# A change to a kernel

A Trainium2 kernel in raw Bass for eight cores. Each change is traced through the code before it is run; then its result is given, and at the end why.

## The inputs

From the reference program:

~~~python
kernel_name = 'mk_seq_postln_d1_jaxref_2048_2bb85c'
def setup_inputs(seed: int = 0):
    np.random.seed(seed)
    _w = jnp.asarray
    def _L0_attn_setup():
        import jax, jax.numpy as jnp
        import numpy as np
        DIM = 2048
        B, T = (8, 2048)
        def _layernorm(x, g, b, eps=1e-05):
            m = jnp.mean(x, axis=-1, keepdims=True)
            v = jnp.mean(jnp.square(x - m), axis=-1, keepdims=True)
            return (x - m) / jnp.sqrt(v + eps) * g + b
        def _shift(x):
            return jnp.pad(x[:, :-1, :], ((0, 0), (1, 0), (0, 0)))
        key = jax.random.key(seed)
        ks = jax.random.split(key, 16)
        d = DIM
        s = 0.02
        inp = {'x': jax.random.normal(ks[0], (B, T, d), dtype=jnp.float32), 'ln1_g': jnp.ones((d,), jnp.float32), 'ln1_b': jnp.zeros((d,), jnp.float32), 'ln2_g': jnp.ones((d,), jnp.float32), 'ln2_b': jnp.zeros((d,), jnp.float32), 'tm_w': jnp.zeros((d,), jnp.float32), 'tm_u': jnp.zeros((d,), jnp.float32), 'tm_mu_r': jax.random.uniform(ks[1], (d,), jnp.float32), 'tm_mu_k': jax.random.uniform(ks[2], (d,), jnp.float32), 'tm_mu_v': jax.random.uniform(ks[3], (d,), jnp.float32), 'tm_Wr': jax.random.normal(ks[4], (d, d), jnp.float32) * s, 'tm_Wk': jax.random.normal(ks[5], (d, d), jnp.float32) * s, 'tm_Wv': jax.random.normal(ks[6], (d, d), jnp.float32) * s, 'tm_Wout': jax.random.normal(ks[7], (d, d), jnp.float32) * s, 'cm_mu_r': jax.random.uniform(ks[8], (d,), jnp.float32), 'cm_mu_k': jax.random.uniform(ks[9], (d,), jnp.float32), 'cm_Wr': jax.random.normal(ks[10], (d, d), jnp.float32) * s, 'cm_Wk': jax.random.normal(ks[11], (d, d), jnp.float32) * s, 'cm_Wv': jax.random.normal(ks[12], (d, d), jnp.float32) * s}
        return inp
    _L0_attn_in = _L0_attn_setup()
    def _L0_ffn_setup():
        import jax, jax.numpy as jnp
        import numpy as np
        B, S, D_IN, D_OUT = (4, 2048, 2048, 2048)
        EPS = 1e-10
        key = jax.random.key(seed)
        kx, kw, kb = jax.random.split(key, 3)
        x = jax.random.normal(kx, (B, S, D_IN), dtype=jnp.float32)
        weight = jax.random.normal(kw, (D_OUT, D_IN), dtype=jnp.float32) * 0.02
        bias = jax.random.normal(kb, (D_OUT,), dtype=jnp.float32) * 0.02
        return {'x': x, 'weight': weight, 'bias': bias}
    _L0_ffn_in = _L0_ffn_setup()
    _d = {
        "L0_attn_x": _L0_attn_in["x"],
        "L0_attn_ln1_g": _L0_attn_in["ln1_g"],
        "L0_attn_ln1_b": _L0_attn_in["ln1_b"],
        "L0_attn_ln2_g": _L0_attn_in["ln2_g"],
        "L0_attn_ln2_b": _L0_attn_in["ln2_b"],
        "L0_attn_tm_w": _L0_attn_in["tm_w"],
        "L0_attn_tm_u": _L0_attn_in["tm_u"],
        "L0_attn_tm_mu_r": _L0_attn_in["tm_mu_r"],
        "L0_attn_tm_mu_k": _L0_attn_in["tm_mu_k"],
        "L0_attn_tm_mu_v": _L0_attn_in["tm_mu_v"],
        "L0_attn_tm_Wr": _L0_attn_in["tm_Wr"],
        "L0_attn_tm_Wk": _L0_attn_in["tm_Wk"],
        "L0_attn_tm_Wv": _L0_attn_in["tm_Wv"],
        "L0_attn_tm_Wout": _L0_attn_in["tm_Wout"],
        "L0_attn_cm_mu_r": _L0_attn_in["cm_mu_r"],
        "L0_attn_cm_mu_k": _L0_attn_in["cm_mu_k"],
        "L0_attn_cm_Wr": _L0_attn_in["cm_Wr"],
        "L0_attn_cm_Wk": _L0_attn_in["cm_Wk"],
        "L0_attn_cm_Wv": _L0_attn_in["cm_Wv"],
        "L0_ffn_weight": _L0_ffn_in["weight"],
        "L0_ffn_bias": _L0_ffn_in["bias"],
    }
    _x0 = _d["L0_attn_x"]
    _d["L0_attn_x"] = jax.random.normal(jax.random.fold_in(jax.random.key(seed), 1), (4, 2048, 2048), dtype=_x0.dtype)
    del _x0
    return _d
~~~

## The kernel

This version passes the check below. Parts that the changes do not touch are left out, as marked.

~~~python
import math
import numpy as np
import concourse.bass as bass
import concourse.mybir as mybir
# ... lines 5 to 10 stand in the diff
D = 2048
CH = 16
# ... lines 13 to 22 stand in the diff
V_G1, V_B1, V_G2, V_B2, V_U, V_MU, V_CMU, V_FB, V_MASK = 0, 1, 2, 3, 4, 5, 8, 10, 11
def _f32(x):
    return np.float32(x)
def unit_order():
    head = [("r", 0), ("k", 0), ("v", 0), ("r", 1), ("k", 1), ("v", 1), ("r", 2)]
    order = [(w, s, b) for b in range(3) for w, s in head]
    for s in range(2, SL):
# ... lines 30 to 40 left out
ORDER = unit_order()
U = {key: i for i, key in enumerate(ORDER)}
ON_ACT = ("r", "k", "ck", "cr")
def eviction_counts():
    act, dve, counts = 0, 0, {}
    for key in ORDER:
        if key[0] in ON_ACT:
            act += 1
            counts[key] = act
        else:
            dve += 1
# ... lines 52 to 77 stand in the diff
    holder = {}
    for i, key in enumerate(keys):
        j = slots[i]
        count[j] = count.get(j, 0) + 1
        use.append(16 * count[j])
        prev.append(last_unit[holder[j]] + 1 if j in holder else 0)
        holder[j] = key
    return keys, slots, use, prev
LOADS, SLOT, LANDED, FREE_AT = load_plan()
LOAD = {key: i for i, key in enumerate(LOADS)}
# ... lines 88 to 98 left out
def lo_of(stage, b):
    if b:
        return 0
    return 1 if stage in ("r", "k", "v", "o") else 2
def build_program():
    nc = bass.Bass("TRN2", target_bir_lowering=False)
    xB = nc.dram_tensor("xB", [3, 128, CH, XP], F32, kind="ExternalInput").ap()
    wt = {w: nc.dram_tensor(f"wt_{w}", [SL, 128, CH, 128], F32, kind="ExternalInput").ap()
# ... lines 107 to 142 stand in the diff
    be = at("be", [128, 2, 344], F32, o_); o_ += 2752
    ones = at("ones", [128, 128], F32, o_); o_ += 512
    vec = at("vec", [128, 12, CH], F32, o_); o_ += 768
    ush = at("ush", [128, CH], F32, o_); o_ += 64
    absacc = at("absacc", [128, 32], F32, o_); o_ += 128
    absacc1 = at("absacc1", [128, 1], F32, o_); o_ += 32
    theta = at("theta", [128, 1], F32, o_); o_ += 32
    scale_t = at("scale_t", [128, 1], F32, o_); o_ += 32
# ... lines 151 to 156 left out
    fx1 = at("fx1", [128, 3, 2], F32, o_); o_ += 32
    fx2 = at("fx2", [128, 3, 2], F32, o_); o_ += 32
# ... lines 159 to 163 left out
    ps = [nc.alloc_psum_tensor(f"ps{i}", [128, 512], F32) for i in range(8)]
    P_SUM, P_SQ = 6, 7
    def sem(name):
        return nc.alloc_semaphore(name)
    s_vec, s_ones, s_con = sem("s_vec"), sem("s_ones"), sem("s_con")
    s_sx = [sem(f"s_sx{i}") for i in range(8)]
    s_xa = [sem(f"s_xa{i}") for i in range(4)]
    s_xp = [sem(f"s_xp{i}") for i in range(8)]
    s_w = [sem(f"s_w{i}") for i in range(16)]
    s_mm, s_ea, s_ed = sem("s_mm"), sem("s_ea"), sem("s_ed")
    s_sq1, s_st1, s_st = sem("s_sq1"), sem("s_st1"), sem("s_st")
    s_msq, s_var, s_rs, s_ab = sem("s_msq"), sem("s_var"), sem("s_rs"), sem("s_ab")
    s_ln = sem("s_ln")
    s_y, s_z = sem("s_y"), sem("s_z")
    s_a1, s_l1, s_fix1, s_fx = sem("s_a1"), sem("s_l1"), sem("s_fix1"), sem("s_fx")
    s_v1 = sem("s_v1")
    s_ff = [sem("s_ff0"), sem("s_ff1")]
    s_abs, s_thm, s_th, s_scr = sem("s_abs"), sem("s_thm"), sem("s_th"), sem("s_scr")
    s_tern = sem("s_tern")
# ... lines 183 to 195 stand in the diff
        return x4h[s0 // 8][:, b, s0 % 8:s0 % 8 + n, :]
    def x4c(b, s):
        return x4h[s // 8][:, b, s % 8, :]
    def bcast(row, n, c0, c1_):
        return row[:, c0:c1_].unsqueeze(1).to_broadcast([128, n, c1_ - c0])
# ... lines 201 to 210 left out
    def z_count(n):
        return 8 * (n + 1) if n < 3 else 24 + 4 * (n - 2)
    def ln_cols(n):
        if n < 3:
# ... lines 215 to 220 stand in the diff
            if n >= 1:
                e.wait_ge(s_st1, 16 * (n - 1) + 2 * (g + 1))
            e.dma_start(out=sx[:, g, :, :], in_=xB[n, :, 2 * g:2 * g + 2, :]).then_inc(s_sx[g], 16)
        def load_xa(n, g):
            q = 8 * n + g
            if q >= 4:
                e.wait_ge(s_l1, 6 * (q - 3))
                if q - 4 < 8:
                    e.wait_ge(s_fix1, q - 3)
            e.dma_start(out=xa[:, q % 4, :, :], in_=xB[n, :, 2 * g:2 * g + 2, :]).then_inc(s_xa[q % 4], 16)
# ... lines 231 to 248 left out
        for h in range(32):
            if h >= 2:
                e.wait_ge(s_abs, h - 1)
            e.dma_start(out=ff_dst(h), in_=half(h)).then_inc(s_ff[h % 2], 16)
        e.wait_ge(s_abs, 32)
        def tern_load(t):
            if t >= 2:
                e.wait_ge(s_tern, t - 1)
# ... lines 257 to 299 stand in the diff
        def load(i):
# ... lines 301 to 316 stand in the diff
        done = 0
        for cst, mu, nj, gi, bi in ((c1, V_MU, 3, V_G1, V_B1), (c2, V_CMU, 2, V_G2, V_B2)):
            g_bc = vec[:, gi:gi + 1, :].to_broadcast([128, nj, CH])
            b_bc = vec[:, bi:bi + 1, :].to_broadcast([128, nj, CH])
# ... lines 321 to 330 left out
        for g in range(8):
            kk = slice(2 * g, 2 * g + 2)
# ... lines 333 to 335 left out
            if g >= 1:
                e.wait_ge(s_fix1, g)
            e.tensor_mul(fx1[:, :, :], zc, c1["mug"][:, :, kk]).then_inc(s_fx, 1)
            e.tensor_mul(fx2[:, :, :], zq, c1["ng"][:, :, kk]).then_inc(s_fx, 1)
            e.wait_ge(s_fx, f + 1)
            e.tensor_add(fx1[:, :, :], fx1[:, :, :], c1["mub"][:, :, kk]).then_inc(s_fx, 1)
            e.wait_ge(s_fx, f + 2)
            e.tensor_add(fx2[:, :, :], fx2[:, :, :], c1["nb"][:, :, kk]).then_inc(s_fx, 1)
            e.wait_ge(s_fx, f + 4)
            e.tensor_scalar(fx2[:, :, :], fx2[:, :, :], vec[:, V_MASK, 0:1], None, ALU.mult).then_inc(s_fx, 1)
# ... lines 346 to 352 stand in the diff
            i += 1
        def fix2(j, out, gate, value, done_sem, f):
# ... lines 355 to 363 left out
            e.tensor_scalar(gx2[:, :], gx2[:, :], vec[:, V_MASK, 0:1], None, ALU.mult).then_inc(s_gx, 1)
# ... lines 365 to 367 left out
        e.wait_ge(s_z, z_count(3))
        e.tensor_copy(zs[:, :, :], X[:, 0, 1:17, 2:4]).then_inc(s_zs, 1)
# ... lines 370 to 381 left out
    def tensor_prog(e):
        def ln1_stats(n):
            e.wait_ge(s_ab, n)
            for g in range(8):
                q = 8 * n + g
                e.wait_ge(s_sx[g], 16 * (n + 1))
                for c in range(2):
                    mm = e.matmul(ps[P_SUM][:, 0:343], ones[:, :], sx[:, g, c, 0:343],
                                  start=(g == 0 and c == 0), stop=(g == 7 and c == 1))
                mm.then_inc(s_st1, 1)
                e.wait_ge(s_sq1, q + 1)
                for c in range(2):
                    mm = e.matmul(ps[P_SQ][:, 0:343], ones[:, :], sqt[:, q % 2, c, 0:343],
                                  start=(g == 0 and c == 0), stop=(g == 7 and c == 1))
# ... lines 396 to 401 stand in the diff
                     start=True, stop=True).then_inc(s_st, 1)
            e.wait_ge(s_sf, 2 * (n - 3) + 2)
            e.matmul(ps[P_SQ][:, c0:343], ones[:, :], S2[S_SET[n]][:, 0, c0:343],
                     start=True, stop=True).then_inc(s_st, 1)
        def unit(w, s, b):
            key = (w, s, b)
# ... lines 408 to 416 stand in the diff
            if w == "o" and first:
                e.wait_ge(s_ed, EV[("v", 15, b)])
            if w == "cr" and first:
# ... lines 420 to 422 left out
            if w == "cv" and first:
                e.wait_ge(s_ea, EV[("ck", 15, b)])
            if w == "ck" and first and b == 0:
                e.wait_ge(s_fk, 1)
            for k in range(CH):
                if w == "r" and first:
                    if b == 0 and k % 2 == 0:
                        e.wait_ge(s_fix1, k // 2 + 1)
                    elif b:
# ... lines 432 to 434 left out
                if w == "ck" and first and b:
                    e.wait_ge(s_lk, 16 * b + k + 1)
# ... lines 437 to 443 stand in the diff
                    rhs = Xh[:, b, k + 1, W + lo:2 * W]
                else:
                    rhs = Xh[:, b, k, lo:W]
                mm = e.matmul(bank(key)[:, lo:W], lhs[:, k, :], rhs,
                              start=(k == 0), stop=(k == CH - 1))
            mm.then_inc(s_mm, 1)
        e.wait_ge(s_ones, 1)
        ln1_stats(0)
        ln1_stats(1)
        for i, key in enumerate(ORDER):
# ... lines 454 to 480 stand in the diff
        def square1(n, g):
            q = 8 * n + g
            e.wait_ge(s_sx[g], 16 * (n + 1))
            if q >= 2:
                e.wait_ge(s_st1, 2 * (q - 1))
            e.activation(sqt[:, q % 2, :, 0:343], sx[:, g, :, 0:343], AF.Square).then_inc(s_sq1, 1)
        def math(n):
            c0, c1_ = ln_cols(n)
            a, bt = al[:, n % 2, c0:c1_], be[:, n % 2, c0:c1_]
            wait_sum(e, n)
            if n >= 2:
                e.wait_ge(s_z, z_count(n - 2))
            e.activation(bt, ps[P_SUM][:, c0:c1_], AF.Square).then_inc(s_msq, 1)
            e.wait_ge(s_var, n + 1)
            e.activation(a, a, AF.Ln, bias=_f32(EPS_LN)).then_inc(s_ln, 1)
            e.wait_ge(s_ln, n + 1)
            e.activation(a, a, AF.Exp, bias=_f32(0.0), scale=_f32(-0.5)).then_inc(s_rs, 1)
# ... lines 498 to 510 left out
        def evict(w, s, b):
            key = (w, s, b)
            lo = lo_of(w, b)
            e.wait_ge(s_mm, U[key] + 1)
            if w in ("r", "k") and s >= 1:
                e.wait_ge(s_ed, EV[("v", s - 1, b)])
            if w == "cr" and s >= 1:
                e.wait_ge(s_ed, EV[("cv", s - 1, b)])
            if w == "k":
                e.activation(s_t[:, b, lo:W], bank(key)[:, lo:W], AF.Sigmoid,
                             bias=ush[:, s:s + 1]).then_inc(s_ea, 1)
            elif w in ("r", "cr"):
                e.activation(r_t[:, b, lo:W], bank(key)[:, lo:W], AF.Sigmoid).then_inc(s_ea, 1)
            else:
                i = U[key] - U[("ck", 0, 0)]
                e.activation(tmp[:, i % 2, lo:W], bank(key)[:, lo:W], AF.Relu).then_inc(s_rl, 1)
                e.wait_ge(s_rl, i + 1)
                e.wait_ge(s_lr, 16 * b + s + 1)
                if b == 0 and s == 0:
                    e.wait_ge(s_zs, 1)
                e.activation(Xh[:, b, s + 1, W + lo:2 * W], tmp[:, i % 2, lo:W],
                             AF.Square).then_inc(s_ea, 1)
        def square(n, p, src, last):
            lo = ln_cols(n)[0] - 1
            e.wait_ge(s_ed, EV[last])
            if p == 0:
                if n in S_PREV:
                    e.wait_ge(s_st, 2 * (S_PREV[n] - 2))
                dst = S2[S_SET[n]]
            else:
                f = FOLD[(n, p)]
                if f >= 2:
                    e.wait_ge(s_fQ, f - 1)
# ... lines 544 to 555 stand in the diff
                         scale=c2["mug"][:, j, k:k + 1]).then_inc(s_a2, 1)
# ... lines 557 to 565 stand in the diff
            square1(0, g)
        math(0)
# ... lines 568 to 571 left out
        math(1)
        e.wait_ge(s_ones, 2)
        for n in (1, 2):
            b = n - 1
            for g in range(8):
# ... lines 577 to 587 left out
                elif g == 6:
                    evict("r", 2, b)
            if n == 1:
                math(2)
        for key in (("r", 0), ("k", 0), ("r", 1), ("k", 1), ("r", 2)):
            evict(*key, 2)
        for s in range(2, SL):
            for w in "rk":
# ... lines 596 to 643 stand in the diff
                if s % 2 == 0 and s >= 2:
                    square3(b, s - 1)
        for b in range(3):
            for s in range(SL - TAIL, SL):
# ... lines 648 to 654 stand in the diff
                for k in range(16):
# ... lines 656 to 667 stand in the diff
                    x3(2, 2 * (s - 8) + 1)
        math(11)
    def vector_prog(e):
        def math(n):
            c0, c1_ = ln_cols(n)
            a, bt = al[:, n % 2, c0:c1_], be[:, n % 2, c0:c1_]
            wait_sq(e, n)
            e.wait_ge(s_msq, n + 1)
            e.scalar_tensor_tensor(a, bt, -1.0, ps[P_SQ][:, c0:c1_], ALU.mult,
                                   ALU.add).then_inc(s_var, 1)
            e.wait_ge(s_rs, n + 1)
            e.scalar_tensor_tensor(bt, ps[P_SUM][:, c0:c1_], -1.0, a, ALU.mult,
                                   ALU.mult).then_inc(s_ab, 1)
        def normalize(n, q, src, size):
            c0, c1_ = ln_cols(n)
            e.wait_ge(s_ab, n + 1)
            e.tensor_mul(src, src, bcast(al[:, n % 2, :], size, c0, c1_)).then_inc(s_y, 1)
            e.wait_ge(s_y, q + 1)
            e.tensor_add(src, src, bcast(be[:, n % 2, :], size, c0, c1_)).then_inc(s_z, 1)
# ... lines 687 to 690 left out
        def lerp1(n, g):
            q = 8 * n + g
            lo = lo_of("r", n)
            e.wait_ge(s_z, q + 1)
            for c in range(2):
                k = 2 * g + c
                for j in range(3):
# ... lines 698 to 704 stand in the diff
            key = ("v", s, b)
            lo = lo_of("v", b)
            i = EV[key] - 1
            e.wait_ge(s_mm, U[key] + 1)
            e.wait_ge(s_ea, max(EV[("k", s, b)], EV[("r", s, b)]))
            e.tensor_mul(tmp[:, i % 2, lo:W], bank(key)[:, lo:W], s_t[:, b, lo:W]).then_inc(s_v1, 1)
            e.wait_ge(s_v1, i + 1)
            e.tensor_mul(mb[:, s, W * b + lo:W * b + W], tmp[:, i % 2, lo:W],
                         r_t[:, b, lo:W]).then_inc(s_ed, 1)
        def absum(h):
            e.wait_ge(s_ff[h % 2], 16 * (h // 2 + 1))
            e.reduce_sum(absacc[:, h:h + 1], ffst[:, h % 2, :], AX.X,
                         apply_absolute_value=True).then_inc(s_abs, 1)
        def tern(t):
            e.wait_ge(s_ff[t % 2], 16 * (16 + t // 2 + 1))
            if t >= 2:
                e.wait_ge(s_wts[t % 2], 16 * (t // 2))
# ... lines 722 to 731 stand in the diff
            cc = slice(1 + lo, 343)
            sum_t, sq_t = S[S_SET[n]], S2[S_SET[n]]
            if p == 1:
                if n in S_PREV:
                    e.wait_ge(s_st, 2 * (S_PREV[n] - 2))
                e.tensor_add(sum_t[:, :, cc], prev, cur).then_inc(s_fS, 1)
            else:
                e.wait_ge(s_fS, FOLD[(n, p - 1)] + 1)
                e.tensor_add(sum_t[:, :, cc], sum_t[:, :, cc], cur).then_inc(s_fS, 1)
                e.wait_ge(s_fQ, FOLD[(n, p - 1)] + 1)
            e.wait_ge(s_sq, SQI[(n, p)] + 1)
            e.tensor_add(sq_t[:, :, cc], sq_t[:, :, cc], sqt[:, f % 2, :, cc]).then_inc(s_fQ, 1)
# ... lines 744 to 751 left out
            e.tensor_add(sq_t[:, 0, cc], sq_t[:, 0, cc], sq_t[:, 1, cc]).then_inc(s_sf, 1)
# ... lines 753 to 763 stand in the diff
                e.wait_ge(s_ed, EV[("o", 2 * p + 1, b)])
                fold(3 + b, p, X[:, b, 2 * p + 1:2 * p + 3, 1 + lo:343],
                     X[:, b, 2 * p - 1:2 * p + 1, 1 + lo:343])
        def z2(b, g):
# ... lines 768 to 779 stand in the diff
            e.wait_ge(s_a2, m + 1)
            if j == 0:
                e.wait_ge(s_mm, U[("o", 15, b)] + 1)
                dst = mb[:, k, W * b + lo:W * b + W]
            else:
                if b == 0:
                    e.wait_ge(s_zs, 1)
                if k:
                    e.wait_ge(s_lr, 16 * b + k)
                dst = Xh[:, b, k, lo:W]
# ... lines 790 to 827 stand in the diff
        e.wait_ge(s_con, 8)
        for n in range(3):
            math(n)
            z1(n, 0)
            for g in range(8):
# ... lines 833 to 837 left out
                if n >= 1 and g == 5:
# ... lines 839 to 871 stand in the diff
                if b == 2 and s < 9:
# ... lines 873 to 898 stand in the diff
                evict_cv(s, b)
                if s % 2 == 0 and s >= 2:
                    fold4(6, "cv", b, s // 2 - 1)
        for b in range(3):
            for s in range(SL - TAIL, SL):
# ... lines 904 to 914 left out
            fold4(6, "cv", b, 7)
            fold_end(6 + b)
        for b in range(3):
            n = 8 + b
            for s in range(SL):
# ... lines 920 to 928 stand in the diff
        math(11)
        for g in range(4):
            z3(11, 2, g)
    with nc.Block() as block:
        @block.sync
        def _(e):
            sync_prog(e)
        @block.scalar
        def _(e):
            scalar_prog(e)
        @block.vector
        def _(e):
            vector_prog(e)
        @block.tensor
        def _(e):
            tensor_prog(e)
        @block.gpsimd
        def _(e):
# ... lines 947 to 954 left out
def kernel(**inp):
# ... lines 956 to 968 left out
    for c in range(8):
# ... lines 970 to 976 left out
        for i in range(3):
            xb[i, :, :, 0:W + 1] = xt[W * i:W * i + W + 1].reshape(W + 1, CH, 128).transpose(2, 1, 0)
        v = vecs.copy()
        v[:, V_MASK, :] = float(half)
        in_maps.append({"xB": xb, "vecs": v, **weights})
    res = run_bass_kernel_spmd(nc, in_maps, core_ids=list(range(8)))
# ... lines 983 to 988 stand in the diff
~~~

## The check

Each version is built for the chip and then run in the instruction-level simulator with its race detector on. The run must end, and the outputs must be finite and agree with the reference within bounds. A version can fail by a data race, a semaphore race, a deadlock, NaN or inf, wrong values, a read of memory that it has not written, or a refusal by the build. The simulator fills memory that was never written with NaN and refuses most reads of bytes that still belong to an earlier tile. The race detector takes semaphore waits and drains, with what follows from them, as order. Queue order serves between TensorE's matmuls and transposes, except in the row-tile case below; on another engine it does not order a compute instruction's write after an earlier compute instruction's read, whatever the distance. It also counts as data races, when nothing orders them, two engines on one PSUM bank and 32-partition quadrant, reads included; two matmuls from different row tiles of one tiling mode into one bank and quadrant; and two Pool instructions in which different Q7 cores both read or both write the same 16 partitions, the cores being counted from each operand's start partition. A wait on an engine's compute instruction covers its earlier compute instructions. Most reads of SBUF or PSUM bytes last written under another tensor's name are refused, padding included.

## Change 1, to the kernel above

~~~diff
--- before.py
+++ after.py
@@ -5,6 +5,7 @@
 from concourse.bass_utils import run_bass_kernel_spmd
 F32 = mybir.dt.float32
 BF16 = mybir.dt.bfloat16
+FP8 = mybir.dt.float8e4
 AF = mybir.ActivationFunctionType
 ALU = mybir.AluOpType
 AX = mybir.AxisListType
@@ -13,10 +14,10 @@
 SL = 16
 W = 342
 T = 3 * W
-XP = 352
+XP = 344
 EARLY = 7
 TAIL = 3
-FF1 = 24
+FF1 = 20
 C_SHIFT = float(-math.log(float(np.float32(1e-8))))
 EPS_LN = 1e-5
 FFN_EPS = 1e-10
@@ -52,26 +53,28 @@
             counts[key] = dve
     return counts
 EV = eviction_counts()
+MPOS = {"k": 0, "v": 1, "r": 2}
+def load_key(w, s, b):
+    return (w, s // 2) if w == "f8" else (w, s)
 def load_plan():
-    keys = []
-    for w, s, b in ORDER:
-        key = (w, s, b) if w == "f8" else (w, s)
+    keys, last_unit = [], {}
+    for i, unit in enumerate(ORDER):
+        key = load_key(*unit)
         if key not in keys:
             keys.append(key)
-    last_unit = {}
-    for i, (w, s, b) in enumerate(ORDER):
-        last_unit[(w, s, b) if w == "f8" else (w, s)] = i
+        last_unit[key] = i
     ring1 = [7 + i for i in range(7)]
-    n_rkv = 48
-    o_first = [ring1[(n_rkv + i) % 7] for i in range(7)]
-    by_o = o_first + [0, 1, 2, 3, 4, 5, 6, 14, 15]
-    ring4 = [j for j in by_o if 8 <= j <= 13] + [14]
+    freed = [ring1[i % 7] for i in range(41, 48)]
+    by_o = freed[:5] + list(range(7)) + freed[5:] + [14, 15]
+    ring4 = [j for j in by_o if 8 <= j <= 14]
     slots = []
     for i, key in enumerate(keys):
         if key[0] in "rkv":
             slots.append(ring1[i % 7])
         elif key[0] in ("o", "ck"):
             slots.append(by_o[key[1]])
+        elif key == ("f8", 7):
+            slots.append(15)
         else:
             slots.append(ring4[(i - 80) % 7])
     count, use, prev = {}, [], []
@@ -107,36 +110,37 @@
           for w in ("r", "k", "v", "o", "ck", "cr", "cv")}
     wtf = nc.dram_tensor("wt_ffn", [SL, 128, CH, 128], F32, kind="ExternalInput").ap()
     vec_d = nc.dram_tensor("vecs", [128, 12, CH], F32, kind="ExternalInput").ap()
-    outB = nc.dram_tensor("outB", [3, 128, CH, W], F32, kind="ExternalOutput").ap()
+    outB = nc.dram_tensor("outB", [3, 128, CH, XP], F32, kind="ExternalOutput").ap()
     x1s = nc.dram_tensor("x1s", [3, 128, CH, XP], F32, kind="Internal").ap()
-    wts = nc.dram_tensor("wts", [SL, 128, CH, 128], BF16, kind="Internal").ap()
+    wts = nc.dram_tensor("wts", [SL // 2, 128, 2, CH, 128], FP8, kind="Internal").ap()
     B0 = (nc.sbuf_base + 31) // 32 * 32
     def at(name, shape, dtype, o):
         end = B0 + o + int(np.prod(shape[1:])) * mybir.dt.size(dtype)
         assert end <= nc.sbuf_top, (name, end)
         return nc.alloc_sbuf_tensor_at(name, shape, dtype, offset=B0 + o)
     mb = at("mb", [128, CH, T], BF16, 0)
-    M = at("M", [128, 3, CH, T], BF16, 32832)
-    sx = at("sx", [128, 8, 2, XP], F32, 10304)
-    X = at("X", [128, 3, 17, 344], F32, 32832)
-    Xh = at("Xh", [128, 3, 17, 688], BF16, 32832)
-    x4h = [at("x4lo", [128, 3, 8, W], F32, 0), at("x4hi", [128, 3, 8, W], F32, 103040)]
-    GRID = 103104
+    M = at("M", [128, 3, 3, CH, XP], BF16, 33024)
+    sx = at("sx", [128, 8, 2, XP], F32, 10816)
+    X = at("X", [128, 3, 17, XP], F32, 33024)
+    Xh = at("Xh", [128, 3, 17, 2 * XP], BF16, 33024)
+    x4h = [at("x4a", [128, 3, 8, XP], F32, 103200), at("x4b", [128, 3, 8, XP], F32, 0)]
+    GRID = 103456
     wsl = [at(f"wsl{j}", [128, CH, 128], BF16, GRID + 4096 * j) for j in range(16)]
+    w8 = [at(f"w8_{j}", [128, 2, CH, 128], FP8, GRID + 4096 * j) for j in range(16)]
     RS = GRID + 14 * 4096
-    r_t = at("r_t", [128, 3, 344], F32, RS + 3 * 1376)
-    s_t = at("s_t", [128, 3, 344], F32, RS)
+    r_t = at("r_t", [128, 3, XP], F32, RS + 3 * 1376)
+    s_t = at("s_t", [128, 3, XP], F32, RS)
     XIN = RS + 6 * 1376
     xa = at("xa", [128, 4, 2, XP], F32, XIN)
-    xp = at("xp", [128, 8, 344], F32, XIN)
+    xp = at("xp", [128, 8, XP], F32, XIN)
     ffst = at("ffst", [128, 2, 1024], F32, XIN)
-    ffsc = at("ffsc", [128, 1024], BF16, XIN + 8192)
+    ffsc = at("ffsc", [128, 1024], FP8, XIN + 8192)
+    w_t = at("w_t", [128, 2, 1024], FP8, XIN + 9216)
     o_ = XIN + 11264
     aT_at = o_
     aT = at("aT", [128, 4, 344], F32, o_); o_ += 5504
     tmp = at("tmp", [128, 2, 344], F32, o_); o_ += 2752
-    sqt = at("sqt", [128, 2, 2, 344], F32, o_)
-    w_t = at("w_t", [128, 2, 1024], BF16, o_); o_ += 5504
+    sqt = at("sqt", [128, 2, 2, 344], F32, o_); o_ += 5504
     S_at = [(o_, o_ + 2752), (aT_at, aT_at + 2752)]
     o_ += 5504
     al = at("al", [128, 2, 344], F32, o_); o_ += 2752
@@ -183,13 +187,26 @@
     s_wts = [sem("s_wts0"), sem("s_wts1")]
     s_sq, s_fS, s_fQ, s_sf = sem("s_sq"), sem("s_fS"), sem("s_fQ"), sem("s_sf")
     s_x1s = [[sem(f"s_x1s{b}{g}") for g in range(4)] for b in range(3)]
+    s_xo = [[sem(f"s_xo{b}{g}") for g in range(4)] for b in range(3)]
+    s_x4 = [[sem(f"s_x4_{b}{g}") for g in range(4)] for b in range(3)]
     s_zs, s_halo = sem("s_zs"), sem("s_halo")
     s_a2, s_lk, s_lr, s_gx = sem("s_a2"), sem("s_lk"), sem("s_lr"), sem("s_gx")
     s_fk, s_fr = sem("s_fk"), sem("s_fr")
     s_rl = sem("s_rl")
-    s_t1, s_t2 = sem("s_t1"), sem("s_t2")
+    s_t1, s_pre = sem("s_t1"), sem("s_pre")
     s_x3b, s_x3f = sem("s_x3b"), sem("s_x3f")
     s_out = [sem(f"s_out{g}") for g in range(4)]
+    def mix_step(b, s):
+        if s < 4 and b:
+            return [(b, 1, 8 + 2 * s), (b, 1, 9 + 2 * s)]
+        if 4 <= s < 12 and b < 2:
+            return [(b + 1, 0, 2 * s - 8), (b + 1, 0, 2 * s - 7)]
+        if s >= 12 and b < 2:
+            return [(b + 1, 1, 2 * s - 24), (b + 1, 1, 2 * s - 23)]
+        return []
+    MIX = [(0, j, k) for j in range(2) for k in range(16)]
+    MIX += [key for b in range(3) for s in range(SL) for key in mix_step(b, s)]
+    MIXI = {key: i for i, key in enumerate(MIX)}
     def bank(key):
         return ps[U[key] % 6]
     def x4(b, s0, n):
@@ -215,6 +232,13 @@
             return 0, 343
         b = n % 3
         return 1 + lo_of("o" if n < 6 else "f8", b), 343
+    CVS = [key for key in ORDER if key[0] == "cv"]
+    def x1_load(e, i):
+        _, s, b = CVS[i]
+        if i >= 8:
+            e.wait_ge(s_pre, i - 7)
+        e.wait_ge(s_x1s[b][s // 4], 16)
+        e.dma_start(out=xp[:, i % 8, :], in_=x1s[b, :, s, :]).then_inc(s_xp[i % 8], 16)
     def sync_prog(e):
         e.dma_start(out=vec[:, :, :], in_=vec_d).then_inc(s_vec, 16)
         def load_sx(n, g):
@@ -257,43 +281,37 @@
             e.dma_start(out=ff_dst(t), in_=half(t)).then_inc(s_ff[t % 2], 16)
         def tern_store(t):
             e.wait_ge(s_tern, t + 1)
-            e.dma_start(out=wts[t // 2, :, 8 * (t % 2):8 * (t % 2) + 8, :],
+            e.dma_start(out=wts[t // 4, :, t // 2 % 2, 8 * (t % 2):8 * (t % 2) + 8, :],
                         in_=w_t[:, t % 2, :].rearrange("p (a q) -> p a q", q=128)
                         ).then_inc(s_wts[t % 2], 16)
         tern_load(0)
         tern_load(1)
         for t in range(FF1):
             tern_store(t)
-            if t + 2 < FF1:
-                tern_load(t + 2)
-        p = 0
+            tern_load(t + 2)
         for b in range(3):
-            for s in range(SL):
-                if p >= 8:
-                    e.wait_ge(s_ed, EV[("o", (p - 8) % SL, (p - 8) // SL)])
-                e.dma_start(out=xp[:, p % 8, 0:343], in_=xB[b, :, s, 0:343]).then_inc(s_xp[p % 8], 16)
-                p += 1
-        e.wait_ge(s_ed, EV[("o", 15, 2)])
-        tern_load(FF1)
-        tern_load(FF1 + 1)
+            e.wait_ge(s_mm, U[("kvv"[b], 15, 2)] + 1)
+            for g in range(4):
+                e.dma_start(out=X[:, b, 4 * g + 1:4 * g + 5, :],
+                            in_=xB[b, :, 4 * g:4 * g + 4, :]).then_inc(s_xo[b][g], 16)
         for t in range(FF1, 32):
             tern_store(t)
             if t + 2 < 32:
                 tern_load(t + 2)
-        cvs = [key for key in ORDER if key[0] == "cv"]
-        for i, (_, s, b) in enumerate(cvs):
-            if i >= 4:
-                e.wait_ge(s_ed, EV[cvs[i - 4]])
-            e.dma_start(out=xp[:, i % 4, 0:343], in_=xB[b, :, s, 0:343]).then_inc(s_xp[i % 4], 16)
-            e.wait_ge(s_x1s[b][s // 4], 16)
-            e.dma_start(out=xp[:, 4 + i % 4, lo_of("cv", b):W],
-                        in_=x1s[b, :, s, lo_of("cv", b):W]).then_inc(s_xp[4 + i % 4], 16)
+        for g in range(4):
+            e.wait_ge(s_mm, U[("ck", max(k for k in range(SL) if SLOT[LOAD[("ck", k)]] <= 7)
+                               if g < 2 else 15, 2)] + 1)
+            for b in range(3):
+                e.dma_start(out=x4(b, 4 * g, 4), in_=xB[b, :, 4 * g:4 * g + 4, :]).then_inc(s_x4[b][g], 16)
+            if g == 1:
+                for i in range(8):
+                    x1_load(e, i)
+        for i in range(8, 48):
+            x1_load(e, i)
         for b in range(3):
-            lo = lo_of("f8", b)
             for g in range(4):
                 e.wait_ge(s_z, z_count(8 + b) + g + 1)
-                e.dma_start(out=outB[b, :, 4 * g:4 * g + 4, lo:W],
-                            in_=x4(b, 4 * g, 4)[:, :, lo:W]).then_inc(s_out[g], 16)
+                e.dma_start(out=outB[b, :, 4 * g:4 * g + 4, :], in_=x4(b, 4 * g, 4)).then_inc(s_out[g], 16)
         for g in range(4):
             e.wait_ge(s_out[g], 48)
     def pool_prog(e):
@@ -301,16 +319,20 @@
             w, s = LOADS[i][0], LOADS[i][1]
             if FREE_AT[i]:
                 e.wait_ge(s_mm, FREE_AT[i])
-            if w == "o" and s >= 7:
-                e.wait_ge(s_mm, U[("v", 15, 2)] + 1)
-            if w == "o" and s >= 14:
+            j = SLOT[i]
+            if w == "o" and j < 7:
+                e.wait_ge(s_mm, U[("r", 15, 2)] + 1)
+            if w == "o" and j >= 14:
                 e.wait_ge(s_ed, EV[("v", 15, 2)])
             if w == "f8":
-                e.wait_ge(s_wts[0], 16 * (s + 1))
-                e.wait_ge(s_wts[1], 16 * (s + 1))
-            src = wts[s] if w == "f8" else wt[w][s]
-            j = SLOT[i]
-            e.dma_start(out=wsl[j][:, :, :], in_=src).then_inc(s_w[j], 16)
+                e.wait_ge(s_wts[0], 32 * (s + 1))
+                e.wait_ge(s_wts[1], 32 * (s + 1))
+                if j == 15:
+                    e.wait_ge(s_ed, EV[("cv", 15, 2)])
+                e.dma_start(out=w8[j][:, :, :, :], in_=wts[s]).then_inc(s_w[j], 16)
+            else:
+                e.dma_start(out=wsl[j][:, :, :], in_=wt[w][s]).then_inc(s_w[j], 16)
+        e.wait_ge(s_sx[4], 16)
         for i in range(EARLY):
             load(i)
         e.wait_ge(s_vec, 16)
@@ -346,7 +368,9 @@
             f += 5
             e.wait_ge(s_fx, f)
             e.wait_ge(s_l1, 6 * (g + 1))
-            e.tensor_add(M[:, :, kk, 2], fx1[:, :, :], fx2[:, :, :]).then_inc(s_fix1, 1)
+            for j in range(3):
+                add = e.tensor_add(M[:, MPOS["rkv"[j]], 0, kk, 2], fx1[:, j, :], fx2[:, j, :])
+            add.then_inc(s_fix1, 1)
         i = EARLY
         while LOADS[i] != ("ck", 0):
             load(i)
@@ -396,6 +420,8 @@
                 mm.then_inc(s_st1, 1)
         def ln_stats(n):
             c0, _ = ln_cols(n)
+            if n == 3:
+                e.wait_ge(s_th, 1)
             e.wait_ge(s_ab, n)
             e.wait_ge(s_sf, 2 * (n - 3) + 1)
             e.matmul(ps[P_SUM][:, c0:343], ones[:, :], S[S_SET[n]][:, 0, c0:343],
@@ -408,9 +434,9 @@
             u = U[key]
             if u >= 6:
                 e.wait_ge(s_ea if ORDER[u - 6][0] in ON_ACT else s_ed, EV[ORDER[u - 6]])
-            li = LOAD[key if w == "f8" else (w, s)]
+            li = LOAD[load_key(w, s, b)]
             e.wait_ge(s_w[SLOT[li]], LANDED[li])
-            lhs = wsl[SLOT[li]]
+            lhs = w8[SLOT[li]][:, s % 2, :, :] if w == "f8" else wsl[SLOT[li]][:, :, :]
             lo = lo_of(w, b)
             c0, c1_ = W * b + lo, W * b + W
             first = s == 0
@@ -437,7 +463,7 @@
                 if w == "f8" and first:
                     e.wait_ge(s_x3b, 16 * b + k + 1)
                 if w in ("r", "k", "v"):
-                    rhs = M[:, "rkv".index(w), k, c0:c1_]
+                    rhs = M[:, MPOS[w], b, k, lo:W]
                 elif w in ("o", "ck"):
                     rhs = mb[:, k, c0:c1_]
                 elif w == "cv":
@@ -454,27 +480,26 @@
             unit(*key)
             if i == EARLY - 1:
                 ln1_stats(2)
-            if key == ("v", 9, 2):
+            if key == ("k", 8, 0):
                 e.wait_ge(s_abs, 33)
                 e.wait_ge(s_ab, 3)
                 e.matmul(ps[P_SUM][:, 0:1], ones[:, :], absacc1[:, :],
                          start=True, stop=True).then_inc(s_thm, 1)
-                e.wait_ge(s_th, 1)
-            if key == ("o", 1, 1):
+            if key == ("o", 3, 1):
                 ln_stats(3)
-            if key == ("o", 1, 2):
+            if key == ("o", 3, 2):
                 ln_stats(4)
-            if key == ("ck", 1, 0):
+            if key == ("ck", 3, 0):
                 ln_stats(5)
-            if key == ("cr", SL - TAIL, 1):
+            if key == ("cr", SL - TAIL + 1, 1):
                 ln_stats(6)
-            if key == ("cr", SL - TAIL, 2):
+            if key == ("cr", SL - TAIL + 1, 2):
                 ln_stats(7)
-            if key == ("f8", 1, 0):
+            if key == ("f8", 3, 0):
                 ln_stats(8)
-            if key == ("f8", 1, 1):
+            if key == ("f8", 3, 1):
                 ln_stats(9)
-            if key == ("f8", 1, 2):
+            if key == ("f8", 3, 2):
                 ln_stats(10)
         ln_stats(11)
     def scalar_prog(e):
@@ -544,12 +569,11 @@
                 dst = sqt[:, f % 2, :, :]
             e.activation(dst[:, :, 1 + lo:343], src, AF.Square).then_inc(s_sq, 1)
         def scaled2(b, j, k):
-            m = 32 * b + 16 * j + k
+            m = MIXI[(b, j, k)]
             lo = lo_of("ck", b)
             e.wait_ge(s_z, z_count(2 + b) + k // 4 + 1)
             if m >= 4:
-                mm = m - 4
-                bb, jj, kk = mm // 32, mm // 16 % 2, mm % 16
+                bb, jj, kk = MIX[m - 4]
                 e.wait_ge(s_lr if jj else s_lk, 16 * bb + kk + 1)
             e.activation(aT[:, m % 4, lo:W], X[:, b, k + 1, lo + 1:343], AF.Identity,
                          bias=vec[:, V_B2, k:k + 1],
@@ -557,9 +581,9 @@
         def x3(b, k):
             lo = lo_of("f8", b)
             e.wait_ge(s_z, z_count(5 + b) + k // 4 + 1)
-            e.activation(Xh[:, b, k, lo:W], x4c(b, k)[:, lo:W], AF.Copy).then_inc(s_x3b, 1)
+            e.activation(Xh[:, b, k, lo:W], x4c(b, k)[:, 1 + lo:343], AF.Copy).then_inc(s_x3b, 1)
             e.wait_ge(s_x3b, 16 * b + k + 1)
-            e.activation(x4c(b, k)[:, lo:W], x4c(b, k)[:, lo:W], AF.Identity,
+            e.activation(x4c(b, k)[:, 1 + lo:343], x4c(b, k)[:, 1 + lo:343], AF.Identity,
                          bias=vec[:, V_FB, k:k + 1]).then_inc(s_x3f, 1)
         e.wait_ge(s_vec, 16)
         for g in range(8):
@@ -596,48 +620,35 @@
                 if (w, s) != ("r", 2):
                     for b in range(3):
                         evict(w, s, b)
-        e.wait_ge(s_wts[0], 16 * (FF1 // 2))
-        e.wait_ge(s_wts[1], 16 * (FF1 // 2))
         for b in range(3):
-            lo = lo_of("o", b)
             for s in range(SL):
                 if s % 2:
                     p = s // 2
-                    square(3 + b, p, X[:, b, 2 * p + 1:2 * p + 3, 1 + lo:343], ("o", s, b))
+                    square(3 + b, p, X[:, b, 2 * p + 1:2 * p + 3, 1 + lo_of("o", b):343], ("o", s, b))
                 if s % 4 == 3:
                     g = s // 4
-                    e.dma_start(out=x1s[b, :, 4 * g:4 * g + 4, lo:W],
-                                in_=X[:, b, 4 * g + 1:4 * g + 5, 1 + lo:343]).then_inc(s_x1s[b][g], 16)
-                if b == 1 and s == 3:
-                    math(3)
+                    e.dma_start(out=x1s[b, :, 4 * g:4 * g + 4, :],
+                                in_=X[:, b, 4 * g + 1:4 * g + 5, :]).then_inc(s_x1s[b][g], 16)
+                if b and s == 4:
+                    math(2 + b)
                 if b == 1 and s >= 9:
                     scaled2(0, 0, s - 9)
                 if b == 2 and s < 9:
                     scaled2(0, 0, 7 + s)
                 if b == 2 and s >= 9:
                     scaled2(0, 1, s - 9)
-                if b == 2 and s == 5:
-                    math(4)
         for k in range(7, 16):
             scaled2(0, 1, k)
-        for s in range(SL):
-            evict("ck", s, 0)
-            scaled2(1, 0, s)
-            if s == 3:
-                math(5)
-        for k in range(16):
-            scaled2(1, 1, k)
-            evict("ck", k, 1)
-        for k in range(16):
-            scaled2(2, 0, k)
-        for s in range(SL):
-            scaled2(2, 1, s)
-            evict("ck", s, 2)
-        e.wait_ge(s_wts[0], 16 * 16)
-        e.wait_ge(s_wts[1], 16 * 16)
+        for b in range(3):
+            for s in range(SL):
+                evict("ck", s, b)
+                if b == 0 and s == 3:
+                    math(5)
+                for key in mix_step(b, s):
+                    scaled2(*key)
         def square3(b, s):
             lo = lo_of("cv", b)
-            square(6 + b, s // 2, x4(b, s - 1, 2)[:, :, lo:W], ("cv", s, b))
+            square(6 + b, s // 2, x4(b, s - 1, 2)[:, :, 1 + lo:343], ("cv", s, b))
         for s in range(SL - TAIL):
             for b in range(3):
                 evict("cr", s, b)
@@ -648,7 +659,7 @@
                 evict("cr", s, b)
                 if s % 2 == 0:
                     square3(b, s - 1)
-                if b >= 1 and s == SL - TAIL:
+                if b >= 1 and s == SL - TAIL + 1:
                     math(5 + b)
             square3(b, SL - 1)
             if b >= 1:
@@ -656,12 +667,12 @@
                     x3(b - 1, k)
         def square5(b, s):
             lo = lo_of("f8", b)
-            square(9 + b, s // 2, x4(b, s - 1, 2)[:, :, lo:W], ("f8", s, b))
+            square(9 + b, s // 2, x4(b, s - 1, 2)[:, :, 1 + lo:343], ("f8", s, b))
         for b in range(3):
             for s in range(SL):
                 if s % 2:
                     square5(b, s)
-                if s == 3:
+                if s == 4:
                     math(8 + b)
                 if b == 0 and s >= 8:
                     x3(2, 2 * (s - 8))
@@ -698,7 +709,7 @@
                     m = (2 * q + c) * 3 + j
                     e.wait_ge(s_a1, m + 1)
                     e.scalar_tensor_tensor(
-                        M[:, j, k, W * n + lo:W * n + W], xa[:, q % 4, c, lo:W],
+                        M[:, MPOS["rkv"[j]], n, k, lo:W], xa[:, q % 4, c, lo:W],
                         c1["ng"][:, j, k:k + 1], aT[:, m % 4, lo:W],
                         ALU.mult, ALU.add).then_inc(s_l1, 1)
         def evict_v(s, b):
@@ -722,10 +733,10 @@
             if t >= 1:
                 e.wait_ge(s_tern, t)
             e.tensor_scalar(ffsc[:, :], ffst[:, t % 2, :], -1.0, theta[:, 0:1],
-                            ALU.mult, ALU.is_gt).then_inc(s_scr, 1)
+                            ALU.mult, ALU.is_gt, saturate=False).then_inc(s_scr, 1)
             e.wait_ge(s_scr, t + 1)
             e.scalar_tensor_tensor(w_t[:, t % 2, :], ffst[:, t % 2, :], theta[:, 0:1], ffsc[:, :],
-                                   ALU.is_gt, ALU.subtract).then_inc(s_tern, 1)
+                                   ALU.is_gt, ALU.subtract, saturate=False).then_inc(s_tern, 1)
         def fold(n, p, cur, prev):
             f = FOLD[(n, p)]
             lo = ln_cols(n)[0] - 1
@@ -753,11 +764,10 @@
         def evict_o(s, b):
             key = ("o", s, b)
             lo = lo_of("o", b)
-            p = 16 * b + s
-            e.wait_ge(s_xp[p % 8], 16 * (p // 8 + 1))
+            e.wait_ge(s_xo[b][s // 4], 16)
             e.wait_ge(s_mm, U[key] + 1)
             e.tensor_add(X[:, b, s + 1, 1 + lo:343], bank(key)[:, lo:W],
-                         xp[:, p % 8, 1 + lo:343]).then_inc(s_ed, 1)
+                         X[:, b, s + 1, 1 + lo:343]).then_inc(s_ed, 1)
         def fold2(b, p):
             lo = lo_of("o", b)
             if p >= 1:
@@ -768,12 +778,14 @@
             lo = lo_of("o", b)
             if b and g == 0:
                 e.wait_ge(s_z, z_count(2 + b))
+                for gg in range(4):
+                    e.wait_ge(s_x1s[b][gg], 16)
                 e.tensor_copy(X[:, b, 1:17, 0], X[:, b - 1, 1:17, 342]).then_inc(s_halo, 1)
             e.wait_ge(s_x1s[b][g], 16)
             e.wait_ge(s_sq, SQI[(3 + b, 7)] + 1)
             normalize(3 + b, z_count(2 + b) + g, X[:, b, 4 * g + 1:4 * g + 5, 1 + lo:343], 4)
         def lerp2(b, j, k):
-            m = 32 * b + 16 * j + k
+            m = MIXI[(b, j, k)]
             lo = lo_of("ck", b)
             if b:
                 e.wait_ge(s_halo, b)
@@ -790,38 +802,44 @@
             e.scalar_tensor_tensor(dst, X[:, b, k + 1, lo:W], c2["ng"][:, j, k:k + 1],
                                    aT[:, m % 4, lo:W], ALU.mult,
                                    ALU.add).then_inc(s_lr if j else s_lk, 1)
-        cvs = {key: i for i, key in enumerate(k_ for k_ in ORDER if k_[0] == "cv")}
+        def preadd(i):
+            _, s, b = CVS[i]
+            lo = lo_of("cv", b)
+            e.wait_ge(s_x4[b][s // 4], 16)
+            e.wait_ge(s_xp[i % 8], 16 * (i // 8 + 1))
+            e.tensor_add(x4c(b, s)[:, 1 + lo:343], x4c(b, s)[:, 1 + lo:343],
+                         xp[:, i % 8, 1 + lo:343]).then_inc(s_pre, 1)
         def evict_cv(s, b):
             key = ("cv", s, b)
             lo = lo_of("cv", b)
-            i = cvs[key]
+            i = CVS.index(key)
+            if i == 0:
+                preadd(0)
             e.wait_ge(s_mm, U[key] + 1)
             e.wait_ge(s_ea, EV[("cr", s, b)])
             e.tensor_mul(tmp[:, i % 2, lo:W], bank(key)[:, lo:W], r_t[:, b, lo:W]).then_inc(s_t1, 1)
-            e.wait_ge(s_xp[4 + i % 4], 16 * (6 + i // 4 + 1))
+            if i + 1 < len(CVS):
+                preadd(i + 1)
+            e.wait_ge(s_pre, i + 1)
             e.wait_ge(s_t1, i + 1)
-            e.tensor_add(tmp[:, i % 2, lo:W], tmp[:, i % 2, lo:W],
-                         xp[:, 4 + i % 4, lo:W]).then_inc(s_t2, 1)
-            e.wait_ge(s_xp[i % 4], 16 * (6 + i // 4 + 1))
-            e.wait_ge(s_t2, i + 1)
-            e.tensor_add(x4c(b, s)[:, lo:W], tmp[:, i % 2, lo:W],
-                         xp[:, i % 4, 1 + lo:343]).then_inc(s_ed, 1)
+            e.tensor_add(x4c(b, s)[:, 1 + lo:343], x4c(b, s)[:, 1 + lo:343],
+                         tmp[:, i % 2, lo:W]).then_inc(s_ed, 1)
         def fold4(n, w, b, p):
             lo = lo_of(w, b)
             if p >= 1:
                 e.wait_ge(s_ed, EV[(w, 2 * p + 1, b)])
-                fold(n + b, p, x4(b, 2 * p, 2)[:, :, lo:W], x4(b, 2 * p - 2, 2)[:, :, lo:W])
+                fold(n + b, p, x4(b, 2 * p, 2)[:, :, 1 + lo:343], x4(b, 2 * p - 2, 2)[:, :, 1 + lo:343])
         def z3(n, b, g):
             lo = lo_of("f8", b)
             e.wait_ge(s_sq, SQI[(n, 7)] + 1)
-            normalize(n, z_count(n - 1) + g, x4(b, 4 * g, 4)[:, :, lo:W], 4)
+            normalize(n, z_count(n - 1) + g, x4(b, 4 * g, 4)[:, :, 1 + lo:343], 4)
         def evict_f8(s, b):
             key = ("f8", s, b)
             lo = lo_of("f8", b)
             e.wait_ge(s_mm, U[key] + 1)
             e.wait_ge(s_x3f, 16 * b + s + 1)
-            e.scalar_tensor_tensor(x4c(b, s)[:, lo:W], bank(key)[:, lo:W], scale_t[:, 0:1],
-                                   x4c(b, s)[:, lo:W], ALU.mult, ALU.add).then_inc(s_ed, 1)
+            e.scalar_tensor_tensor(x4c(b, s)[:, 1 + lo:343], bank(key)[:, lo:W], scale_t[:, 0:1],
+                                   x4c(b, s)[:, 1 + lo:343], ALU.mult, ALU.add).then_inc(s_ed, 1)
         e.memset(ones[:, :], 1.0 / 2048.0).then_inc(s_ones, 1)
         e.wait_ge(s_vec, 16)
         e.tensor_scalar_add(ush[:, :], vec[:, V_U, :], C_SHIFT).then_inc(s_ones, 1)
@@ -839,33 +857,35 @@
                     evict_v(1, n - 1)
         evict_v(0, 2)
         evict_v(1, 2)
+        t = 0
         for s in range(2, SL):
             for b in range(3):
                 evict_v(s, b)
-            if s < 9:
-                for h in range(5 * (s - 2), min(5 * (s - 1), 32)):
-                    absum(h)
-            if s == 9:
-                e.wait_ge(s_abs, 32)
-                e.reduce_sum(absacc1[:, :], absacc[:, :], AX.X,
-                             apply_absolute_value=False).then_inc(s_abs, 1)
-                e.wait_ge(s_thm, 1)
-                e.tensor_scalar_mul(scale_t[:, :], ps[P_SUM][:, 0:1], 1.0 / 2048.0).then_inc(s_th, 1)
-                e.wait_ge(s_th, 1)
-                e.tensor_scalar(theta[:, :], scale_t[:, :], 0.5, 0.5 * FFN_EPS,
-                                ALU.mult, ALU.add).then_inc(s_th, 1)
-                e.wait_ge(s_th, 2)
-            if s >= 10:
-                for t in range(4 * (s - 10), 4 * (s - 9)):
+                if s < 8:
+                    for h in range(6 * (s - 2) + 2 * b, min(6 * (s - 2) + 2 * b + 2, 32)):
+                        absum(h)
+                if s >= 9 and t < FF1:
                     tern(t)
+                    t += 1
+                if s == 7 and b == 2:
+                    e.wait_ge(s_abs, 32)
+                    e.reduce_sum(absacc1[:, :], absacc[:, :], AX.X,
+                                 apply_absolute_value=False).then_inc(s_abs, 1)
+                if s == 8 and b == 0:
+                    e.wait_ge(s_thm, 1)
+                    e.tensor_scalar_mul(scale_t[:, :], ps[P_SUM][:, 0:1], 1.0 / 2048.0).then_inc(s_th, 1)
+                    e.wait_ge(s_th, 1)
+                    e.tensor_scalar(theta[:, :], scale_t[:, :], 0.5, 0.5 * FFN_EPS,
+                                    ALU.mult, ALU.add).then_inc(s_th, 1)
+                    e.wait_ge(s_th, 2)
         for b in range(3):
             for s in range(SL):
                 evict_o(s, b)
                 if s % 2 and s >= 3:
                     fold2(b, s // 2 - 1)
-                if b == 1 and s == 3:
-                    math(3)
-                if b == 1 and s in (4, 6, 8, 10):
+                if b and s == 4:
+                    math(2 + b)
+                if b == 1 and s in (5, 7, 9, 11):
                     z2(0, s // 2 - 2)
                 if b == 1 and s >= 9:
                     lerp2(0, 0, s - 9)
@@ -873,26 +893,25 @@
                     lerp2(0, 0, 7 + s)
                 if b == 2 and s >= 9:
                     lerp2(0, 1, s - 9)
-                if b == 2 and s == 5:
-                    math(4)
             fold2(b, 7)
             fold_end(3 + b)
         for k in range(7, 16):
             lerp2(0, 1, k)
-        for g in range(4):
-            z2(1, g)
-        for k in range(16):
-            lerp2(1, 0, k)
-            if k == 3:
+        for b in range(2):
+            for g in range(4):
+                z2(1 + b, g)
+            if b == 0:
                 math(5)
-        for k in range(16):
-            lerp2(1, 1, k)
-        for g in range(4):
-            z2(2, g)
-        for j in range(2):
-            for k in range(16):
-                lerp2(2, j, k)
-        for t in range(FF1, 32):
+            for s in range(4, SL):
+                for key in mix_step(b, s):
+                    lerp2(*key)
+                if b == 1 and s == 11:
+                    for t in range(FF1, FF1 + 6):
+                        tern(t)
+            for s in range(4):
+                for key in mix_step(b + 1, s):
+                    lerp2(*key)
+        for t in range(FF1 + 6, 32):
             tern(t)
         for s in range(SL - TAIL):
             for b in range(3):
@@ -920,9 +939,9 @@
                 evict_f8(s, b)
                 if s % 2 and s >= 3:
                     fold4(9, "f8", b, s // 2 - 1)
-                if s == 3:
+                if s == 4:
                     math(n)
-                if s in (4, 6, 8, 10):
+                if s in (5, 7, 9, 11):
                     z3(n, (b + 2) % 3, s // 2 - 2)
             fold4(9, "f8", b, 7)
             fold_end(9 + b)
@@ -983,6 +1002,6 @@
     out = np.empty((4, 2048, D), dtype=np.float32)
     for c, r in enumerate(res.results):
         b, half = c // 2, c % 2
-        o = np.asarray(r["outB"]).transpose(0, 3, 2, 1).reshape(T, D)
+        o = np.asarray(r["outB"])[:, :, :, 1:W + 1].transpose(0, 3, 2, 1).reshape(T, D)
         out[b, half * 1024:(half + 1) * 1024, :] = o[2:T]
     return out
~~~

### Trace

1. Hunks in order.
 - `FP8` added. `XP` 352→344, `FF1` 24→20.
 - `load_plan`: f8 keys become pairs (w, s//2); `by_o`, `ring4` and slot 15 for f8 7.
 - Layout: `M` becomes [w,b,k,344]; x4 and xa are resized; new `w8`; `ffsc` and `w_t` become FP8, with `w_t` moved to XIN+9216.
 - New semaphores `s_xo`, `s_x4`, `s_pre` and the `MIX` order; `x1_load`.
 - Sync: X and x4 are preloaded from xB; terns are reordered; outB is stored whole.
 - Pool: slot waits, `s_sx[4]`, and three fix1 adds.
 - PE: `w8` lhs and moved statistics.
 - ACT: `scaled2` order; both `s_wts` waits removed.
 - DVE: `preadd`, in-place cv, moved terns and absums. Host: output slice.

2. Layout bytes. `mb` is 16·1026·2 = 32832, under 33024. `sx` is 22016 at 10816, ending at 32832. `M` is 3·3·16·344·2 = 99072, ending at 132096; slot 7 starts at 103456+28672 = 132128. X is 70176, ending at 103200. x4a is 33024, ending at 136224, exactly slot 8. x4b ends at 33024, where X begins. In the XIN area, xa and xp take 11008, ffst 0..8192, ffsc 8192..9216, w_t 9216..11264. The regions fit, but xp now shares bytes with w_t.

3. Slots. `freed` is 13,7,8,9,10,11,12, so `by_o` is 13,7,8,9,10,0..6,11,12,14,15. ring4 is 13,8..12,14. M reaches into slots 0..6; `if w == "o" and j < 7` waits for unit (r,15,2), the last r reader. Slots 14 and 15 wait for v(15,2), the last user of r_t and s_t. Later r_t lies at RS+4128, inside slot 15 only, and f8 7 waits for cv(15,2). w8 is written and read under its own name, with s_w counts from the same plan. This closes.

4. X preload. X[0] spans relative bytes 0..23392, inside M's k block (0..33024). X[1] ends at 46784, in k and v. X[2] ends at 70176, reaching r from 66048. The waits are `U[("kvv"[b], 15, 2)]`. If r, k, v is the order at s=15, as the evictions suggest, r is covered by the v wait. `evict_o` waits `s_xo[b][s // 4]` at 16. Each semaphore has one DMA. This closes.

5. x1s round trip. ACT stores whole rows 0..343; columns 0 and 343 come from the xB load, so they are written under X. `z2` waits for the four `s_x1s` before the halo write at column 0. The halo read is column 342, bytes 1368..1371, while the ck evictions write Xh columns up to 683, ending at byte 1368. No overlap.

6. Mix order. ACT at b=0, s=4..11 gives (1,0,0..15); s=12..15 gives (1,1,0..7); b=1, s=0..3 gives (1,1,8..15). DVE runs `range(4, SL)` with b, then `range(4)` with b+1: the same sequence, so aT[m%4] agrees. Can ck evictions block? evict ck(4,1) needs `s_lr` 21, from (1,1,4), whose scaled2 ran at b=0, s=14. evict ck(8,1) needs (1,1,8), issued at b=1, s=0. No cycle.

7. theta. absum at s=7, b=0 covers h=30,31; the reduction after evict_v(7,2) makes s_abs 33. PE waits for that after k(8,0), later than v(7,2); DVE waits `s_thm` after evict_v(8,0), which PE issues after the matmul. The new `s_th` wait in `ln_stats(3)` protects the P_SUM read. This closes.

8. Tern values. ffsc is 0 or 1 and w_t is −1, 0 or 1, exact in FP8. tern_store writes `wts[t//4, :, t//2%2, 8*(t%2)...]`; pair s needs 4(s+1) stores, two per parity: 32(s+1). Right. The skill does not say whether an FP8 stationary may go with a BF16 moving operand; nothing printed refuses it.

9. fix1 uses three Pool adds into three M blocks, column 2, with the increment on the last; that covers the earlier ones under the check's rule. The next g rewrites fx1 after `e.wait_ge(s_fix1, g)`. This closes.

10. cv in place. preadd(i) waits s_x4 and s_xp at 16(i//8+1). x1_load(i) for i≥8 waits s_pre i−7, so preadd(i−8) has read its slot. For tmp[i%2]: add(i−1) waited s_t1 ≥ i, meaning mul(i−1), which follows add(i−2); so add(i−2)'s read is ordered before mul(i). This closes.

11. x4 preload. Slots ≤7 are held by ck k=1 and 5..11, so g<2 waits for ck(11,2); g≥2 waits for ck(15,2), which ends mb's reads. Good.

12. xp over the tern area. The first eight `x1_load` have no s_pre wait; they write xp slots 0..7. Slot 6 is 8256..9632 and slot 7 is 9632..11008. w_t[0] is 9216..10240 and w_t[1] is 10240..11264. Who still uses those bytes? ffst and ffsc: sync passed `e.wait_ge(s_tern, t + 1)` with t=31, so DVE is done with them. But tern_store(30) reads w_t[0] and tern_store(31) reads w_t[1] by DMA. Which wait covers their completion?

13. Waits on s_wts:
 - DVE tern(31) waits `s_wts[1]` at 16·15, and tern(30) `s_wts[0]` at 16·15. Sync inherits these through s_tern 32, covering stores up to 29 only.
 - Pool's f8 load s=7 waits 256, which is all of them, but f8 follows ck in LOADS and feeds only f8 units.
 - ACT's `e.wait_ge(s_wts[0], 16 * 16)` is removed, and was on ACT anyway.
 Sync's own path to x1_load(6) is s_tern 32, s_mm for ck(11,2), and s_x1s. ck(11,2) depends on ck weights, lerp2 and evictions, none after stores 30 and 31. s_x1s is raised in the o stage, earlier still.

14. Does the shared sync queue order them? The Trainium skill's DMA page states that two DMAs through one engine are not ordered as a kernel needs, that nothing orders DMAs across the 16 engines, and that the completion semaphore is the ordering available. The check likewise takes only waits and drains as order. The six x4 loads between them add distance, not order. So the store of w_t[0] (read, bytes 9216..9632 for xp[6], to 10240 for xp[7]) and the store of w_t[1] (10240..11008) are unordered with the loads into xp[6] and xp[7].

15. Remaining places. outB stores whole x4 rows, loaded whole from xB, and the host slice 1:W+1 matches the shifted columns. math(3..5) moved to s=4 with statistics after s=3 units: evict_o(4,2) needs only PE, so no cycle. The cv-stage DVE math lines are left out; statistics after cr(14,b) need only evictions already made.

16. Ranking. The one fault is the write of xp[6] and xp[7] over w_t while the last two tern stores may still read it. It is missing on every schedule as an order, though in time the stores probably finish first. No deadlock, shape or naming fault appears before it. The forecast is a data race in SBUF.

Verdict before the run: it fails with a data race (chance of passing: 20 in 100).

### Result

The version passed the check. It also gave the right result on a Trainium2 chip.

## Why change 1 passed

A near version deadlocked:

~~~text
DeadlockException: Deadlock detected!
simulate(): machine quiescent with 5 timeline(s) still parked — deadlock:
  Core 0: DVE waits for PE, PE waits for DVE.
  Core 0: DVE is stuck at I-3068 (EventSemaphore, just before kernel.py:720): s_mm (Sem139) is 76 and must be >= 79. PE I-6695 (Matmult, kernel.py:471) would add 1, but comes 18 instructions after I-6677, where PE is stuck; 307 more instructions would add to it.
  Core 0: PE is stuck at I-6677 (EventSemaphore, just before kernel.py:471): s_th (Sem161) is 0 and must be >= 1. DVE I-3074 (TensorScalarPtr, kernel.py:875) would add 1, but comes 6 instructions after I-3068, where DVE is stuck; 1 more instruction would add to it.
[cut]
~~~

From that version to this one:

~~~diff
--- before.py
+++ after.py
@@ -421,4 +421,6 @@
         def ln_stats(n):
             c0, _ = ln_cols(n)
+            if n == 3:
+                e.wait_ge(s_th, 1)
             e.wait_ge(s_ab, n)
             e.wait_ge(s_sf, 2 * (n - 3) + 1)
@@ -484,5 +486,4 @@
                 e.matmul(ps[P_SUM][:, 0:1], ones[:, :], absacc1[:, :],
                          start=True, stop=True).then_inc(s_thm, 1)
-                e.wait_ge(s_th, 1)
             if key == ("o", 3, 1):
                 ln_stats(3)
@@ -900,9 +901,9 @@
             for g in range(4):
                 z2(1 + b, g)
+            if b == 0:
+                math(5)
             for s in range(4, SL):
                 for key in mix_step(b, s):
                     lerp2(*key)
-                if b == 0 and s == 8:
-                    math(5)
                 if b == 1 and s == 11:
                     for t in range(FF1, FF1 + 6):
~~~

The riskiest move is the threshold. PE raises `s_thm` after `("k", 8, 0)`, and DVE reads `ps[P_SUM]` only after `evict_v(8, 0)`, which needs unit v(8,0). PE must not stop in between, yet must not overwrite bank 6 before that read. The line `if n == 3: e.wait_ge(s_th, 1)` in `ln_stats` allows both: it stands at the next writer of the bank, in the o stage, where the wait for `s_sf`, raised by a later DVE compute instruction, already covers that read.

The near version had `e.wait_ge(s_th, 1)` directly after the threshold matmul. Its message fits: `s_mm` is 76, so k(8,0) is done; DVE needs 79, v(8,0), before it can raise `s_th`; PE waits for `s_th` before issuing v(8,0). The deciding rule, from the code and message, is that each engine executes its own stream in order, so neither wait can end.

The other difference looks like a second cycle (not run). ACT's `math(5)` precedes its `scaled2` calls and waits for `s_var` from DVE's `math(5)`. The near version put that behind `lerp2` calls which wait for those `scaled2` results. Now `if b == 0: math(5)` comes before them.

The trace in hindsight. Step 14 went wrong. It is true that no semaphore wait covers stores 30 and 31 before the loads into `xp[6]` and `xp[7]`. But the DMA page was applied too broadly: it denies that an earlier write has landed, while saying that an earlier descriptor has finished reading when a later one on that engine's queue completes. Here the earlier access is a read.

Both transfers are issued from SP with 128 partitions outermost on both sides, so k is 16 and each partition goes to the same engine. That makes safety likely on the chip, though the page does not literally time the later write. The simulator reported nothing, so its detector likely accepts this pair; the stated check rules do not say so.

Step 7 correctly closed `s_th`, without weighing where PE's wait had to stand. Step 4's condition, the order r, k, v at s=15, is supported: with 72 units before s=8, the message's 76 and 79 place k(8,0) and v(8,0) in that order, in the same loop over s. Step 15 is wrong about `math(5)`, which did not move to s=4: ACT runs it after `evict("ck", 3, 0)`, and DVE runs it after `z2(1, g)`, ahead of the `lerp2` loop. The step also overlooks that `evict_o` waits for `s_xo`, though its finding of no cycle stands.

To carry over. When a producer's result is consumed after a later unit of the same producer, put the wait that protects the bank at its next writer, not after the producing matmul. For two DMAs of one queue over the same partitions, separate a write after a read from a read after a write before calling a race.
